# A change to a kernel

A Trainium2 kernel in raw Bass. Each change is traced through the code before it is run; then its result is given, and at the end why.

## The inputs

The reference program's inputs, by name, type and shape:

~~~text
x: float32 [4, 256, 256]
ctx_512: float32 [4, 256, 64]
L0_xattn_W_k: float32 [64, 64]
L0_xattn_b_k: float32 [64]
L0_xattn_ln_gamma: float32 [256]
L0_xattn_ln_beta: float32 [256]
L0_ffn_w_gate: float32 [256, 1024]
L0_ffn_w_up: float32 [256, 1024]
L0_ffn_w_down: float32 [1024, 256]
L1_xattn_Wq: float32 [2048, 256]
L1_xattn_w_kc_q: float32 [16, 128, 192]
L1_xattn_w_kc_kv: float32 [16, 128, 64]
L1_xattn_W_qr: float32 [16, 192, 64]
L1_xattn_W_kr: float32 [16, 64, 64]
L1_xattn_Wo: float32 [256, 2048]
L1_ffn_gate_weight: float32 [32, 256]
L1_ffn_gate_up_proj: float32 [32, 192, 256]
L1_ffn_down_proj: float32 [32, 256, 96]
L1_ffn_merge_groups: int32 [32]
L1_ffn_dominant_experts: int32 [8]
~~~

## The kernel

This version passes the check below. Parts that the changes do not touch are left out, as marked.

~~~python
from contextlib import ExitStack
import numpy as np
import concourse.bass as bass
from concourse import mybir
P = 128
NB = 4
S = 256
TT = 2
D = 256
DC = 64
FFN = 1024
NH = 16
HK = 128
DQ = 192
NP = NH // 2
NE = 32
NG = 8
EI = 96
# ... lines 19 to 25 stand in the diff
ACT = mybir.ActivationFunctionType
AX = mybir.AxisListType
F32 = mybir.dt.float32
# ... lines 29 to 31 left out
def misc_order():
    order = [("T", 0), ("T", 1), ("T", 2), ("T", 3), ("T", 4), ("T", 5)]
    order += [("T", 6), ("T", 7), ("T", 8), ("T", 9), ("T", 10)]
    for u in range(STEPS):
        if u < 24:
# ... lines 37 to 44 stand in the diff
    with ExitStack() as ctx:
        def sb(name, shape, dt=F32, stack=ctx):
            return stack.enter_context(nc.sbuf_tensor(name, shape, dt))
        def sem(name):
            return ctx.enter_context(nc.semaphore(name))
        def overlay(*sets):
            def size(spec):
                n = 2 if spec[2] == BF16 else 4
                for k in spec[1][1:]:
                    n *= k
                return n
            most = max(sum(map(size, s)) for s in sets)
            tiles = {}
            for i, s in enumerate(sets):
                stack = ExitStack() if i < len(sets) - 1 else ctx
                for spec in s:
                    tiles[spec[0]] = sb(*spec, stack=stack)
                if stack is not ctx:
                    stack.close()
                elif (pad := most - sum(map(size, s))) > 0:
                    sb(f"pad_{s[0][0]}", [P, pad // 4], F32)
            return tiles
        X = sb("X", [P, NB * TT, D])
# ... lines 68 to 70 left out
        WH = sb("WH", [P, 2 * 2 * FFN], F32R)
        WL = sb("WL", [P, 2 * 2 * FFN], F32R)
        MH = sb("MH", [P, 2, NH * DC], F32R)
        ML = sb("ML", [P, 2, NH * DC], F32R)
        NN = sb("NN", [P, NP, D])
        KRH = sb("KRH", [P, NB * S], F32R)
        KRL = sb("KRL", [P, NB * S], F32R)
        KVN = sb("KVN", [P, NB * TT, DC])
        ident = sb("ident", [P, P])
        st6 = sb("st6", [P, TT, 6])
        st6s = sb("st6s", [P, TT, 6])
        mv = sb("mv", [P, 2, TT, 2])
        mvs = sb("mvs", [P, 2, TT, 2])
        var_eps = sb("var_eps", [P, TT])
        rstd = sb("rstd", [P, 2, TT])
        rstds = sb("rstds", [P, 2, TT])
        half = sb("half", [P, TT])
        negmax = sb("negmax", [P, 4, 4])
        rowsum = sb("rowsum", [P, 4, 4])
        rowrcp = sb("rowrcp", [P, 4, 4])
        dom = sb("dom", [1, NG], I32)
        mg = sb("mg", [P, NE], I32)
        r1 = overlay([("wq", [P, NH, D], F32), ("kcq", [P, NH, DQ], F32), ("qr", [P, 2, NH, DC], F32)],
                     [("qS0", [P, NH, S], F32R), ("qS1", [P, NH, S], F32R)])
        r2 = overlay([("woT", [P, NH, D], F32)],
                     [("ctx0", [P, NP, S], F32), ("ctx1", [P, NP, S], F32)])
# ... lines 97 to 107 stand in the diff
                      ("f2", [P, 2, S], BF16), ("wins", [P, 4, S], BF16)],
                     [("stageM", [P, 2, WM], F32), ("sg0", [P, 2, 384], F32), ("sg1", [P, 2, 384], F32),
                      ("act0", [P, GC], F32), ("act1", [P, GC], F32),
                      ("actT0", [P, 6, P], F32), ("actT1", [P, 6, P], F32)])
        r5 = overlay([("krB", [P, NP, P], F32), ("kckv", [P, NH, DC], F32)],
                     [("wd", [P, 8, D], F32)],
                     [("dnT", [P, 6, D], F32)])
        r6 = overlay([("simn", [P, TT, S], F32), ("gamma", [P, S], F32), ("beta", [P, S], F32), ("outS", [P, S], F32R)],
# ... lines 116 to 122 stand in the diff
        wsum = sb("wsum", [P, NG])
        tsum = sb("tsum", [P, 1])
        trcp = sb("trcp", [P, 1])
        wtg = sb("wtg", [P, NG])
        simn, gamma, beta, outS = (r6[k] for k in ("simn", "gamma", "beta", "outS"))
        onehot, pgrp, prob, left, psel = (r6[k] for k in ("onehot", "pgrp", "prob", "left", "psel"))
        wq, kcq, qr = r1["wq"], r1["kcq"], r1["qr"]
        qS = [r1["qS0"], r1["qS1"]]
# ... lines 131 to 138 stand in the diff
        stageM, sg, actb, actT = r4["stageM"], [r4["sg0"], r4["sg1"]], [r4["act0"], r4["act1"]], [r4["actT0"], r4["actT1"]]
        krB, kckv, wd, dnT = r5["krB"], r5["kckv"], r5["wd"], r5["dnT"]
        bank = ctx.enter_context(nc.psum_tensor("bank", [P, 8, 512], F32))
        ld_x = [sem(f"ld_x{b}") for b in range(NB)]
        ld_kv, ld_gb, ld_rope, ld_wgu, ld_wd, ld_moe, ld_dn, ld_idx, ld_id = (
# ... lines 144 to 147 left out
        dve_step, pool_step = sem("dve_step"), sem("pool_step")
        ln_stats, ln_rstd, ln_norm, ln_T, ln_hi = (sem(k) for k in ("ln_stats", "ln_rstd", "ln_norm", "ln_T", "ln_hi"))
        misc_done = sem("misc_done")
        x_done = sem("x_done")
        kvT_ready, kvT_hi, kvT_lo, kv_ready, kv_hi, kv_lo = (
            sem(k) for k in ("kvT_ready", "kvT_hi", "kvT_lo", "kv_ready", "kv_hi", "kv_lo"))
        out_ready, out_hi, out_lo, sim_ready, sim_stats, sim_rstd, sim_max, sim_exp = (
            sem(k) for k in ("out_ready", "out_hi", "out_lo", "sim_ready", "sim_stats", "sim_rstd", "sim_max", "sim_exp"))
        fD, fD_out, fE, fE_out, fM, fM_hi, fM_lo, fN, fN_out = (
            sem(k) for k in ("fD", "fD_out", "fE", "fE_out", "fM", "fM_hi", "fM_lo", "fN", "fN_out"))
        w_hi, w_lo, ffn_G, ffn_U, ffn_silu, ffn_h, ffn_abs, ffn_cmp, ffn_hs, ffn_D = (
            sem(k) for k in ("w_hi", "w_lo", "ffn_G", "ffn_U", "ffn_silu", "ffn_h", "ffn_abs", "ffn_cmp", "ffn_hs", "ffn_D"))
        q_ready, q_hi, sc_ready, sc_max, p_exp, p_rcp, p_norm, pt_ready, pt_out0, pt_out1, pv_ready, ctx_out, o_ready, rope_done = (
# ... lines 161 to 169 left out
        def f32(ap):
            return ap.bitcast(F32)
        def xin_done(eng, n):
            b = n % 4
            for stage_, s_, count in ((0, out_ready, b + 1), (1, ffn_U, 2 * b + 2), (2, q_ready, 8 * b + 8),
# ... lines 175 to 179 left out
        def _(sp):
            sp.dma_start(ctxA[0:65, :], ins["ctxA"]).then_inc(ld_kv, 16)
            sp.dma_start(WkA[0:65, :], ins["WkA"]).then_inc(ld_kv, 16)
            sp.dma_start(ident[:, :], ins["ident"]).then_inc(ld_id, 16)
            for b in range(NB):
                sp.dma_start(X[:, 2 * b:2 * b + 2, :], ins["x"][b].rearrange("(t p) d -> p t d", p=P)).then_inc(ld_x[b], 16)
            sp.dma_start(gamma[:, :], ins["gamma"].partition_broadcast(P)).then_inc(ld_gb, 16)
            sp.dma_start(beta[:, :], ins["beta"].partition_broadcast(P)).then_inc(ld_gb, 16)
            for c in range(4):
                hs = slice(4 * c, 4 * c + 4)
                for tile, name in ((kcq, "kcq"), (wq, "wq"), (kckv, "kckv"), (woT, "woT")):
                    sp.dma_start(tile[:, hs], ins[name][:, hs]).then_inc(ld_fold[c], 16)
# ... lines 192 to 205 stand in the diff
            for t in range(2):
                sp.dma_start(stageM[:, t, 0:NE], ins["gwT"][:, t, :]).then_inc(ld_moe, 16)
            for g in range(NG):
                for s in range(2):
                    at = NE + s * GC + g * EI
                    sp.dma_start(stageM[:, :, at:at + EI],
                                 ins["gup"][bass.ds(expert[g], 1), s].rearrange("a p t c -> p (a t) c")).then_inc(ld_moe, 16)
            for g in range(NG):
                done = 0
                while done < EI:
                    row = g * EI + done
                    k = min(EI - done, P - row % P)
                    sp.dma_start(dnT[row % P:row % P + k, row // P, :],
                                 ins["dn"][bass.ds(expert[g], 1), done:done + k].rearrange("a i d -> (a i) d")).then_inc(ld_dn, 16)
                    done += k
            for t in range(NB * TT):
                sp.wait_ge(x_out, t + 1)
                sp.dma_start(out[t // 2, (t % 2) * P:(t % 2 + 1) * P, :], X[:, t, :]).then_inc(stored, 16)
            sp.wait_ge(stored, 16 * NB * TT)
        N_DN = sum(len({(g * EI) // P, (g * EI + EI - 1) // P}) for g in range(NG))
        @block.gpsimd
        def _(pool):
            step = [0]
            def link(ins_):
                step[0] += 1
                ins_.then_inc(pool_step, 1)
                pool.wait_ge(pool_step, step[0])
            link(pool.memset(half[:], -0.5))
            def ln(n):
                pool.wait_ge(ln_stats, n + 1)
                link(pool.tensor_scalar(var_eps[:], mv[:, n % 2, :, 1], LN_EPS, 1.0, ALU.add, ALU.mult))
                pool.tensor_tensor(rstd[:, n % 2, :], var_eps[:], half[:], ALU.pow).then_inc(ln_rstd, 1)
                pool.wait_ge(ln_rstd, n + 1)
            def sim(b):
                pool.wait_ge(sim_stats, b + 1)
                link(pool.tensor_scalar(var_eps[:], mvs[:, b % 2, :, 1], SIM_EPS, 1.0, ALU.add, ALU.mult))
                pool.tensor_tensor(rstds[:, b % 2, :], var_eps[:], half[:], ALU.pow).then_inc(sim_rstd, 1)
                pool.wait_ge(sim_rstd, b + 1)
            ln(0)
            ln(1)
# ... lines 246 to 252 stand in the diff
                for h in range(4):
                    last = pool.tensor_scalar(Pb[u % 2][:, h, :], Pb[u % 2][:, h, :], rowrcp[:, u % 4, h:h + 1], 1.0,
# ... lines 255 to 264 stand in the diff
            def ln_high(n):
                act.wait_ge(ln_T, n + 1)
                if n >= 2:
                    xin_done(act, n - 2)
                act.activation(XH[:, n % 2, :, :], bank[:, 7, :].rearrange("p (t s) -> p t s", t=2),
                               ACT.Copy).then_inc(ln_hi, 1)
            for c in range(2):
                act.wait_ge(kvT_ready, c + 1)
                act.activation(KTH[:, c * 512:(c + 1) * 512], bank[:, c, :], ACT.Copy).then_inc(kvT_hi, 1)
            for c in range(2):
                act.wait_ge(kv_ready, c + 1)
                act.activation(KVH[:, 4 * c:4 * c + 4, :], bank[:, 2 + c, :].rearrange("p (g d) -> p g d", g=4),
                               ACT.Copy).then_inc(kv_hi, 1)
            def fold_out(i):
                if i < NP:
                    for c in range(2):
                        act.wait_ge(fD, 2 * i + c + 1)
                        if i >= 1:
                            act.wait_ge(fE, i)
                        act.activation(lat[0:96, c, :, :], bank[0:96, c, :].rearrange("p (j d) -> p j d", j=2),
                                       ACT.Copy).then_inc(fD_out, 1)
                    act.wait_ge(fN, i + 1)
                    act.activation(NN[:, i, :], bank[:, 6, 0:D], ACT.Copy).then_inc(fN_out, 1)
                if i >= 1:
                    act.wait_ge(fM, i)
                    act.activation(MH[:, :, (i - 1) * P:i * P], bank[:, 3, 0:2 * P].rearrange("p (t d) -> p t d", t=2),
# ... lines 291 to 304 stand in the diff
                                          accum_out=rowsum[:, b % 4, it:it + 1])
                last.then_inc(sim_exp, 1)
            def w_high(i):
                if i == 0:
# ... lines 309 to 316 stand in the diff
                act.wait_ge(ffn_G, u + 1)
                if b >= 2:
# ... lines 319 to 325 left out
                if u % 2 == 1:
                    ln_high(6 + u // 2)
            def q_high(b, pr):
                act.wait_ge(q_ready, 8 * b + pr + 1)
                if b >= 2:
                    act.wait_ge(sc_ready, 8 * (b - 1))
                at = 7 if b else pr % 4
                act.activation(qS[b % 2][0:64, 2 * pr, :], bank[0:64, at, 0:S], ACT.Copy)
                act.activation(qS[b % 2][64:128, 2 * pr + 1, :], bank[64:128, at, 0:S], ACT.Copy).then_inc(q_hi, 1)
            for pr in range(NP):
                q_high(0, pr)
            ln_high(10)
            for u in range(STEPS):
                if 2 <= u <= UNITS + 1:
# ... lines 340 to 343 left out
                    act.activation(PT[v // 2 % 2][:, 1, :, (v % 2) * P:(v % 2 + 1) * P],
                                   bank[:, 5, :].rearrange("p (h s) -> p h s", h=4), ACT.Copy).then_inc(pt_out1, 1)
# ... lines 346 to 355 left out
                if u in (4, 5, 6, 7):
# ... lines 357 to 360 left out
                    act.activation(WHm[:, t, a:a + WM // 2], stageM[:, t, a:a + WM // 2], ACT.Copy).then_inc(m_hi, 1)
# ... lines 362 to 371 left out
            for t in range(8):
# ... lines 373 to 379 left out
                act.activation(actT[t % 2][:].rearrange("p (a c) s -> p a (c s)", a=2),
                               bank[:, 2 * (t % 2):2 * (t % 2) + 2, 0:384], ACT.Copy).then_inc(at_out, 1)
        @block.vector
        def _(dve):
            step = [0]
            def mark(ins_):
                step[0] += 1
                ins_.then_inc(dve_step, 1)
            def sync():
                dve.wait_ge(dve_step, step[0])
            def ln_start(n):
                b, stage_ = n % 4, n // 4
                if stage_ == 0:
                    dve.wait_ge(ld_x[b], 16)
# ... lines 394 to 400 stand in the diff
                    mark(dve.bn_stats(st6[:, it, :], X[:, 2 * b + it, :]))
                sync()
                for it in range(TT):
                    last = dve.bn_aggr(mv[:, n % 2, it, :], st6[:, it, :])
                last.then_inc(ln_stats, 1)
            def ln_finish(n):
# ... lines 407 to 410 left out
                for it in range(TT):
                    last = dve.tensor_scalar(XN[:, it, :], X[:, 2 * b + it, :], mv[:, n % 2, it, 0:1], rstd[:, n % 2, it:it + 1],
                                             ALU.subtract, ALU.mult)
                last.then_inc(ln_norm, 1)
            def ln_low(n):
                dve.wait_ge(ln_T, n + 1)
                dve.wait_ge(ln_hi, n + 1)
                dve.tensor_tensor(XL[:, n % 2, :, :], bank[:, 7, :].rearrange("p (t s) -> p t s", t=2),
                                  f32(XH[:, n % 2, :, :]), ALU.subtract).then_inc(misc_done, 1)
            ln_start(0)
            ln_start(1)
            for c in range(2):
                dve.wait_ge(kvT_hi, c + 1)
                dve.tensor_tensor(KTL[:, c * 512:(c + 1) * 512], bank[:, c, :], f32(KTH[:, c * 512:(c + 1) * 512]),
                                  ALU.subtract).then_inc(kvT_lo, 1)
            for c in range(2):
                dve.wait_ge(kv_hi, c + 1)
                dve.tensor_tensor(KVL[:, 4 * c:4 * c + 4, :], bank[:, 2 + c, :].rearrange("p (g d) -> p g d", g=4),
                                  f32(KVH[:, 4 * c:4 * c + 4, :]), ALU.subtract).then_inc(kv_lo, 1)
# ... lines 430 to 433 left out
            def fold_step(i):
                if i >= 1:
                    dve.wait_ge(fM_hi, i)
                    dve.tensor_tensor(ML[:, :, (i - 1) * P:i * P], bank[:, 3, 0:2 * P].rearrange("p (t d) -> p t d", t=2),
                                      f32(MH[:, :, (i - 1) * P:i * P]), ALU.subtract).then_inc(fM_lo, 1)
                if i < NP:
                    dve.wait_ge(fE, i + 1)
# ... lines 441 to 450 stand in the diff
                if b >= 1:
                    dve.wait_ge(sim_stats, b)
                simb = bank[:, 5, :].rearrange("p (t s) -> p t s", t=2)
                for it in range(TT):
                    mark(dve.bn_stats(st6s[:, it, :], simb[:, it, :]))
                sync()
# ... lines 457 to 463 stand in the diff
                                           ALU.subtract, ALU.mult))
                if b == 0:
                    dve.wait_ge(ld_gb, 32)
                sync()
                mark(dve.tensor_tensor(simn[:], simn[:], gamma[:, :].unsqueeze(1).broadcast_to([P, TT, S]), ALU.mult))
                sync()
                mark(dve.tensor_tensor(simn[:], simn[:], beta[:, :].unsqueeze(1).broadcast_to([P, TT, S]), ALU.add))
# ... lines 471 to 511 stand in the diff
                                  X[:, 2 * b:2 * b + 2, :], ALU.add).then_inc(x_done, 1)
            for u in range(8):
# ... lines 514 to 516 left out
                dve.tensor_tensor(h[:], bank[:, 4:6, :].rearrange("p a (k s) -> p (a k) s", k=2), h[:], ALU.mult).then_inc(ffn_h, 1)
                dve.wait_ge(ffn_abs, u + 1)
                pairs = ab[:].rearrange("p (a c) s -> p a c s", c=2)
                mark(dve.tensor_tensor(g1[:], pairs[:, :, 0, :], pairs[:, :, 1, :], ALU.is_ge))
                mark(dve.tensor_tensor(g2[:], ab[:, 0:2, :], ab[:, 2:4, :], ALU.is_ge))
                mark(dve.tensor_tensor(g3[:, 0, :], ab[:, 0, :], ab[:, 3, :], ALU.is_ge))
# ... lines 523 to 525 left out
                mark(dve.tensor_tensor(e2[:], g2[:], g3[:], ALU.add))
                mark(dve.tensor_tensor(f2[:, 0, :], g2[:, 0, :], g3[:, 1, :], ALU.add))
                mark(dve.tensor_tensor(f2[:, 1, :], g2[:, 1, :], g3[:, 0, :], ALU.add))
                sync()
                mark(dve.tensor_tensor(wins[:, 0, :], e2[:, 0, :], g1[:, 0, :], ALU.add))
                mark(dve.tensor_tensor(wins[:, 1, :], e2[:, 1, :], g1[:, 0, :], ALU.subtract))
                mark(dve.tensor_tensor(wins[:, 2, :], g1[:, 1, :], f2[:, 0, :], ALU.subtract))
                mark(dve.tensor_tensor(wins[:, 3, :], f2[:, 1, :], g1[:, 1, :], ALU.add))
                sync()
                for k, (at, op) in enumerate(((1.5, ALU.is_ge), (0.5, ALU.is_ge), (-0.5, ALU.is_ge), (1.5, ALU.is_le))):
                    last = dve.scalar_tensor_tensor(h[:, k, :], wins[:, k, :], at, h[:, k, :], op, ALU.mult)
                last.then_inc(ffn_hs, 1)
                if u % 2 == 1:
                    ln_low(6 + u // 2)
                    if u >= 3:
                        add_x(u // 2 - 1)
                    ln_start(7 + u // 2)
                    ln_finish(7 + u // 2)
            def q_low(b, pr):
                q = qS[b % 2]
                at = 7 if b else pr % 4
                dve.wait_ge(q_hi, 8 * b + pr + 1)
# ... lines 548 to 557 stand in the diff
                    dve.wait_ge(pt_ready, 2 * v + 1)
                    if v // 2 >= 2:
                        dve.wait_ge(pv_ready, v // 2 - 1)
                    dve.tensor_copy(PT[v // 2 % 2][:, 0, :, (v % 2) * P:(v % 2 + 1) * P],
                                    bank[:, 4, :].rearrange("p (h s) -> p h s", h=4)).then_inc(pt_out0, 1)
                if 1 <= u <= UNITS:
                    v = u - 1
                    dve.wait_ge(p_exp, v + 1)
                    dve.reciprocal(rowrcp[:, v % 4, :], rowsum[:, v % 4, :]).then_inc(p_rcp, 1)
                if u < UNITS:
                    dve.wait_ge(sc_ready, u + 1)
# ... lines 569 to 579 stand in the diff
                    ln_low(10 + u // 8)
                if u >= 4 and u % 2 == 0 and u <= UNITS + 2:
                    w = (u - 4) // 2
# ... lines 583 to 589 stand in the diff
                    ln_start(11 + u // 8)
                if u in (7, 15, 23, 31):
                    ln_finish(11 + u // 8)
                if u in (5, 6, 7, 8):
                    c = u - 5
                    t, a = c // 2, (c % 2) * (WM // 2)
# ... lines 596 to 604 stand in the diff
                mark(dve.max(mx8[:, :], logits))
                sync()
                dve.tensor_scalar(rneg[:, :], mx8[:, 0:1], -1.0, None, ALU.mult).then_inc(r_max, 1)
                dve.wait_ge(r_exp, t + 1)
                pr_ = prob[:, t % 2, :]
                mark(dve.max(top8[:, :], pr_))
                sync()
                mark(dve.match_replace(left[:, :], top8[:, :], pr_, -1.0))
                mark(dve.tensor_reduce(tsum[:, :], top8[:, :], AX.X, ALU.add))
                sync()
                mark(dve.scalar_tensor_tensor(psel[:, :], left[:, :], 0.0, pr_, ALU.is_lt, ALU.mult))
                mark(dve.reciprocal(trcp[:, :], tsum[:, :]))
                sync()
                mark(dve.tensor_tensor(pgrp[:], onehot[:], psel[:, :].unsqueeze(1).broadcast_to([P, NG, NE]), ALU.mult))
                sync()
                mark(dve.tensor_reduce(wsum[:, :], pgrp[:], AX.X, ALU.add))
                sync()
                mark(dve.tensor_scalar(wtg[:, :], wsum[:, :], trcp[:, 0:1], None, ALU.mult))
# ... lines 623 to 633 left out
            def finish(t):
                dve.wait_ge(dn_ready, t + 1)
                dve.tensor_tensor(X[:, t, :], bank[:, 6, 0:D], X[:, t, :], ALU.add).then_inc(x_out, 1)
# ... lines 637 to 650 left out
        def _(pe):
# ... lines 652 to 658 left out
            def misc_free(use):
                if MISC[use] > 0:
                    pe.wait_ge(misc_done, MISC[use])
            def misc_emptied(*use):
                pe.wait_ge(misc_done, MISC[use] + 1)
# ... lines 664 to 681 left out
            def fold(i):
                if i < NP:
                    if i % 2 == 0:
                        pe.wait_ge(ld_fold[i // 2], 96)
                    for c in range(2):
                        h = 2 * i + c
                        if i >= 1:
                            pe.wait_ge(fD_out, h - 1)
                        for j in range(2):
                            last = pe.matmul(bank[0:96, c, j * D:(j + 1) * D], kcq[:, h, j * 96:(j + 1) * 96], wq[:, h, :],
                                             start=True, stop=True)
                        last.then_inc(fD, 1)
                    if i >= 1:
                        pe.wait_ge(fN_out, i)
                    for c in range(2):
                        last = pe.matmul(bank[64 * c:64 * c + 64, 6, 0:D], kckv[:, 2 * i + c, :], woT[:, 2 * i + c, :],
                                         start=True, stop=True)
                    last.then_inc(fN, 1)
                if i >= 1:
                    pe.wait_ge(fE_out, i)
                    if i >= 2:
                        pe.wait_ge(fM_lo, i - 1)
                    for t in range(2):
                        last = pe.matmul(bank[:, 3, t * P:(t + 1) * P], Esb[:, t * P:(t + 1) * P], krB[:, i - 1, :],
                                         start=True, stop=True)
                    last.then_inc(fM, 1)
                if i < NP:
                    pe.wait_ge(fD_out, 2 * i + 2)
                    if i >= 1:
                        pe.wait_ge(fE_out, i)
                    for j in range(2):
                        for c in range(2):
                            last = pe.matmul(bank[64 * c:64 * c + 64, 2, 0:D], qr[0:96, j, 2 * i + c, :], lat[0:96, c, j, :],
                                             start=(j == 0), stop=(j == 1))
                    last.then_inc(fE, 1)
            pe.wait_ge(kv_lo, 2)
            pe.wait_ge(kvT_lo, 2)
            for b in range(NB):
                slot = b % 2
                misc_emptied("T", b)
                if b >= 1:
# ... lines 723 to 728 stand in the diff
                    pe.wait_ge(sim_max, b)
                for it in range(TT):
                    for n, k in enumerate((KTH, KTL)):
# ... lines 732 to 738 stand in the diff
                b, mh = u // 2, u % 2
                slot = b % 2
                if mh == 0:
                    misc_emptied("T", 4 + b)
                if u == 0:
                    pe.wait_ge(w_lo, 4)
                    pe.wait_ge(fM_lo, NP)
                    pe.wait_ge(fE_out, NP)
                if u >= 2:
                    pe.wait_ge(ffn_silu, u - 1)
                for s in range(2):
                    if s == 1:
                        if u == 0:
                            pe.wait_ge(x_done, 4)
# ... lines 753 to 760 left out
            def down(b):
                pe.wait_ge(ffn_hs, 2 * b + 2)
                pe.wait_ge(x_done, 4 + b)
                if b == 0:
                    pe.wait_ge(ld_wd, 16)
                    pe.wait_ge(fN_out, NP)
                for it in range(TT):
                    for j in range(8):
                        last = pe.matmul(bank[:, 6, it * D:(it + 1) * D], hb[(2 * b + j // 4) % 4][:, j % 4, it * P:(it + 1) * P],
                                         wd[:, j, :], start=(j == 0), stop=(j == 7))
                last.then_inc(ffn_D, 1)
# ... lines 772 to 777 left out
            def queries(b, pr):
                if pr == 0:
                    misc_emptied("T", 8 + b)
                if b:
                    misc_free(("Q", b, pr))
                elif pr == 0:
                    pe.wait_ge(ffn_silu, 8)
                elif pr >= 4:
                    pe.wait_ge(q0_low, pr - 3)
                cols = slice(pr * P, (pr + 1) * P)
                three(bank[:, 7 if b else pr % 4, 0:S], [(MH[:, t, cols], ML[:, t, cols], XH[:, b % 2, t, :], XL[:, b % 2, t, :])
                                        for t in range(2)]).then_inc(q_ready, 1)
            def scores(u):
                b, quad, it = u // 8, u % 8 // 2, u % 2
                if b:
                    misc_emptied("Q", b, 2 * quad + 1)
                elif u < 2:
                    pe.wait_ge(q0_low, NP)
                if u == 0:
                    pe.wait_ge(rope_done, 1)
# ... lines 798 to 813 left out
            def context(w):
# ... lines 815 to 817 left out
                if w == 0:
                    pe.wait_ge(x_done, 8)
                else:
                    pe.wait_ge(ctx_out, w)
                for c in range(2):
                    for lt in range(2):
                        for j in range(2):
# ... lines 825 to 837 stand in the diff
                edges = (0, 416, 800, 1184, WM)
                for c in range(2 * half_, 2 * half_ + 2):
                    at = (2 * (t % 2) if half_ == 0 else 4) + c % 2
                    a, z = edges[c], edges[c + 1]
                    last = three(bank[:, at, 0:z - a],
                                 [(XH[:, b % 2, k, it * P:(it + 1) * P], XL[:, b % 2, k, it * P:(it + 1) * P],
                                   WHm[:, k, a:z], WLm[:, k, a:z]) for k in range(2)])
                last.then_inc(u_ready if half_ else g_ready, 1)
            def moe_gate(t):
                if t == 0:
                    pe.wait_ge(m_lo, 4)
                    pe.wait_ge(p_exp, UNITS - 1)
# ... lines 850 to 867 left out
            def moe_down(t):
# ... lines 869 to 872 left out
                else:
                    pe.wait_ge(x_out, t)
# ... lines 875 to 884 stand in the diff
                if u < UNITS:
                    scores(u)
                if u < 24:
                    queries(u // 8 + 1, u % 8)
                if u in (8, 16, 24):
                    ln_transpose(10 + u // 8)
                if u == UNITS + 1:
                    moe_gate(0)
                if u % 2 == 0 and 4 <= u <= UNITS + 2:
# ... lines 894 to 901 stand in the diff
                if t in (1, 3):
                    ln_transpose(14 + t // 2)
# ... lines 904 to 909 left out
def layout(i):
# ... lines 911 to 913 left out
    ctxT = ctx.transpose(2, 0, 1).reshape(DC, NB * S)
    ctxA = np.concatenate([ctxT, np.ones((1, NB * S), f)])
# ... lines 916 to 918 left out
    wd = i["L0_ffn_w_down"].reshape(2, P, 4, D).transpose(1, 0, 2, 3)
# ... lines 920 to 928 left out
    kN = ctx.reshape(NB * TT, P, DC).transpose(1, 0, 2)
# ... lines 930 to 947 left out
def kernel(**inputs):
# ... lines 949 to 952 left out
    ins = {k: nc.dram_tensor(f"in_{k}", v.shape, mybir.dt.from_np(v.dtype), kind="ExternalInput").ap()
# ... lines 954 to 958 left out
~~~

## The check

Each version is built for the chip and then run in the instruction-level simulator with its race detector on. The run must end, and the outputs must be finite and agree with the reference within bounds. A version can fail by a data race, a semaphore race, a deadlock, NaN or inf, wrong values, a read of memory that it has not written, or a refusal by the build. The simulator fills memory that was never written with NaN and refuses most reads of bytes that still belong to an earlier tile.

## Change 1, to the kernel above

~~~diff
--- before.py
+++ after.py
@@ -19,7 +19,7 @@
 GC = NG * EI
 WM = NE + 2 * GC
 UNITS = NB * 8
-STEPS = UNITS + 5
+STEPS = UNITS + 6
 LN_EPS = 1e-5
 SIM_EPS = 1e-6 * D
 ALU = mybir.AluOpType
@@ -37,8 +37,8 @@
             order.append(("Q", u // 8 + 1, u % 8))
         if u in (8, 16, 24):
             order.append(("T", 10 + u // 8))
-        if u % 8 == 4 and u > 8:
-            order.append(("O", u // 8 - 1))
+        if u % 8 in (4, 5) and u > 8:
+            order.append(("O", u // 8 - 1, u % 8 - 4))
     return order + [("T", 14), ("T", 15)]
 def two_layers(nc, ins, out):
     MISC = {use: i for i, use in enumerate(misc_order())}
@@ -97,11 +97,12 @@
         r3 = overlay([("ctxA", [P, NB * S], F32), ("KTH", [P, NB * S], F32R), ("KTL", [P, NB * S], F32R),
                       ("KVH", [P, NB * TT, P], F32R), ("KVL", [P, NB * TT, P], F32R),
                       ("lat", [P, 2, 2, D], F32)],
+                     [("kT", [P, NB * S], F32), ("kTrot", [P, NB * S], F32), ("cosT", [P, S], F32),
+                      ("sinT", [P, S], F32), ("kN", [P, NB * TT, DC], F32), ("kNrot", [P, NB * TT, DC], F32),
+                      ("cosN", [P, TT, DC], F32), ("sinN", [P, TT, DC], F32)],
                      [("P0", [P, 4, S], F32), ("P1", [P, 4, S], F32),
                       ("PT0", [P, 2, 4, S], F32), ("PT1", [P, 2, 4, S], F32)])
-        r4 = overlay([("stage", [P, 2 * 2 * FFN], F32), ("kT", [P, NB * S], F32), ("kTrot", [P, NB * S], F32),
-                      ("cosT", [P, S], F32), ("sinT", [P, S], F32), ("kN", [P, NB * TT, DC], F32),
-                      ("cosN", [P, TT, DC], F32), ("sinN", [P, TT, DC], F32), ("Esb", [P, D], F32)],
+        r4 = overlay([("stage", [P, 2 * 2 * FFN], F32), ("Esb", [P, D], F32)],
                      [("hb0", [P, 4, S], F32), ("hb1", [P, 4, S], F32), ("hb2", [P, 4, S], F32),
                       ("hb3", [P, 4, S], F32), ("ab", [P, 4, S], F32), ("g1", [P, 2, S], BF16),
                       ("g2", [P, 2, S], BF16), ("g3", [P, 2, S], BF16), ("e2", [P, 2, S], BF16),
@@ -116,7 +117,6 @@
                      [("onehot", [P, NG, NE], F32), ("pgrp", [P, NG, NE], F32),
                       ("prob", [P, 2, NE], F32), ("left", [P, NE], F32), ("psel", [P, NE], F32)])
         WkA = sb("WkA", [P, P])
-        kNrot = sb("kNrot", [P, NB * TT, DC])
         mx8 = sb("mx8", [P, 8])
         rneg = sb("rneg", [P, 1])
         top8 = sb("top8", [P, 8])
@@ -131,8 +131,9 @@
         woT, ctxT = r2["woT"], [r2["ctx0"], r2["ctx1"]]
         ctxA, KTH, KTL, KVH, KVL, lat = (r3[k] for k in ("ctxA", "KTH", "KTL", "KVH", "KVL", "lat"))
         Pb, PT = [r3["P0"], r3["P1"]], [r3["PT0"], r3["PT1"]]
-        stage, kT, kTrot, cosT, sinT, kN, cosN, sinN = (
-            r4[k] for k in ("stage", "kT", "kTrot", "cosT", "sinT", "kN", "cosN", "sinN"))
+        stage = r4["stage"]
+        kT, kTrot, cosT, sinT, kN, kNrot, cosN, sinN = (
+            r3[k] for k in ("kT", "kTrot", "cosT", "sinT", "kN", "kNrot", "cosN", "sinN"))
         Esb = r4["Esb"]
         hb = [r4[f"hb{i}"] for i in range(4)]
         ab, g1, g2, g3, e2, f2, wins = (r4[k] for k in ("ab", "g1", "g2", "g3", "e2", "f2", "wins"))
@@ -192,14 +193,14 @@
                 sp.dma_start(qr[0:96, :, hs], ins["qr"][:, :, hs]).then_inc(ld_fold[c], 16)
                 sp.dma_start(krB[:, 2 * c:2 * c + 2], ins["krB"][:, 2 * c:2 * c + 2]).then_inc(ld_fold[c], 16)
             sp.dma_start(stage[:], ins["wgu"]).then_inc(ld_wgu, 16)
-            for tile, name in ((kT, "kT"), (kTrot, "kTrot"), (cosT, "cosT"), (sinT, "sinT"), (kN, "kN"),
-                               (kNrot, "kNrot"), (cosN, "cosN"), (sinN, "sinN")):
-                sp.dma_start(tile[:], ins[name]).then_inc(ld_rope, 16)
             sp.dma_start(dom[:, :], ins["dom"]).then_inc(ld_idx, 16)
             sp.dma_start(mg[:, :], ins["mg"].partition_broadcast(P)).then_inc(ld_idx, 16)
             sp.wait_ge(fM, NP)
             sp.wait_ge(fN, NP)
             sp.dma_start(wd[:], ins["wd"]).then_inc(ld_wd, 16)
+            for tile, name in ((kT, "kT"), (kTrot, "kTrot"), (cosT, "cosT"), (sinT, "sinT"), (kN, "kN"),
+                               (kNrot, "kNrot"), (cosN, "cosN"), (sinN, "sinN")):
+                sp.dma_start(tile[:], ins[name]).then_inc(ld_rope, 16)
             sp.wait_ge(ld_idx, 32)
             expert = [sp.value_load(dom[0:1, g:g + 1], min_val=0, max_val=NE - 1) for g in range(NG)]
             sp.wait_ge(x_done, 8)
@@ -246,7 +247,24 @@
             for b in range(NB):
                 ln(b + 2)
                 sim(b)
-            for n in range(6, 11):
+            ln(6)
+            pool.wait_ge(ld_rope, 16 * 8)
+            kT4 = kT[:].rearrange("p (b l) -> p b l", b=NB)
+            kTrot4 = kTrot[:].rearrange("p (b l) -> p b l", b=NB)
+            kN4 = kN[:].rearrange("p (b t) d -> p b t d", b=NB)
+            kNrot4 = kNrot[:].rearrange("p (b t) d -> p b t d", b=NB)
+            for t in range(TT):
+                for tab, dst in ((cosN, kN4), (sinN, kNrot4)):
+                    link(pool.tensor_tensor(dst[:, :, t, :], dst[:, :, t, :],
+                                            tab[:, t, :].unsqueeze(1).broadcast_to([P, NB, DC]), ALU.mult))
+            link(pool.tensor_tensor(KVN[:], kN[:], kNrot[:], ALU.add))
+            link(pool.tensor_tensor(kT4, kT4, cosT[:, :].unsqueeze(1).broadcast_to([P, NB, S]), ALU.mult))
+            link(pool.tensor_tensor(kTrot4, kTrot4, sinT[:, :].unsqueeze(1).broadcast_to([P, NB, S]), ALU.mult))
+            ln(7)
+            link(pool.tensor_tensor(kT[:], kT[:], kTrot[:], ALU.add))
+            link(pool.tensor_copy(KRH[:], kT[:]))
+            pool.tensor_tensor(KRL[:], kT[:], f32(KRH[:]), ALU.subtract).then_inc(rope_done, 1)
+            for n in range(8, 11):
                 ln(n)
             def scale(u):
                 pool.wait_ge(p_rcp, u + 1)
@@ -255,10 +273,10 @@
                                               ALU.mult, ALU.mult)
                 last.then_inc(p_norm, 1)
             for u in range(STEPS):
+                if 1 <= u <= UNITS:
+                    scale(u - 1)
                 if u in (6, 14, 22, 30):
                     ln(11 + u // 8)
-                if 1 <= u <= UNITS:
-                    scale(u - 1)
             ln(15)
         @block.scalar
         def _(act):
@@ -291,14 +309,7 @@
                                    ACT.Copy).then_inc(fM_hi, 1)
             ln_high(0)
             ln_high(1)
-            for b in range(NB):
-                act.wait_ge(out_ready, b + 1)
-                if b >= 1:
-                    act.wait_ge(sim_ready, b)
-                act.activation(outS[:, :], bank[:, 4, 0:S], ACT.Copy).then_inc(out_hi, 1)
-                ln_high(b + 2)
-                fold_out(2 * b)
-                fold_out(2 * b + 1)
+            def sim_softmax(b):
                 act.wait_ge(sim_max, b + 1)
                 for it in range(TT):
                     last = act.activation(simn[:, it, :], simn[:, it, :], ACT.Exp, bias=negmax[:, b % 4, it:it + 1],
@@ -309,8 +320,22 @@
                     act.wait_ge(ld_wgu, 16)
                 act.activation(WH[:, i * 1024:(i + 1) * 1024], stage[:, i * 1024:(i + 1) * 1024],
                                ACT.Copy).then_inc(w_hi, 1)
-            for i in range(4):
-                w_high(i)
+            for b in range(NB):
+                act.wait_ge(out_ready, b + 1)
+                if b >= 1:
+                    act.wait_ge(sim_ready, b)
+                act.activation(outS[:, :], bank[:, 4, 0:S], ACT.Copy).then_inc(out_hi, 1)
+                if b >= 1:
+                    sim_softmax(b - 1)
+                fold_out(2 * b)
+                ln_high(b + 2)
+                if b == 3:
+                    w_high(0)
+                    w_high(1)
+                fold_out(2 * b + 1)
+            sim_softmax(NB - 1)
+            w_high(2)
+            w_high(3)
             fold_out(NP)
             for u in range(8):
                 b = u // 2
@@ -394,7 +419,7 @@
                 elif stage_ < 3:
                     dve.wait_ge(x_done, n - 3)
                 else:
-                    dve.wait_ge(misc_done, MISC["O", b] + 1)
+                    dve.wait_ge(misc_done, MISC["O", b, 1] + 1)
                 if n >= 1:
                     dve.wait_ge(ln_stats, n)
                 for it in range(TT):
@@ -441,10 +466,25 @@
                     if i >= 1:
                         dve.wait_ge(fM, i)
                     dve.tensor_copy(Esb[:, :], bank[:, 2, 0:D]).then_inc(fE_out, 1)
+            def sim_update(b):
+                dve.wait_ge(sim_exp, b + 1)
+                mark(dve.reciprocal(rowrcp[:, b % 4, 0:TT], rowsum[:, b % 4, 0:TT]))
+                sync()
+                for it in range(TT):
+                    last = dve.scalar_tensor_tensor(X[:, 2 * b + it, :], simn[:, it, :], rowrcp[:, b % 4, it:it + 1],
+                                                    X[:, 2 * b + it, :], ALU.mult, ALU.add)
+                last.then_inc(x_done, 1)
+            def w_low(c):
+                dve.wait_ge(w_hi, c + 1)
+                dve.tensor_tensor(WL[:, c * 1024:(c + 1) * 1024], stage[:, c * 1024:(c + 1) * 1024],
+                                  f32(WH[:, c * 1024:(c + 1) * 1024]), ALU.subtract).then_inc(w_lo, 1)
             for b in range(NB):
                 dve.wait_ge(out_hi, b + 1)
                 dve.tensor_tensor(outS[64:128, :], bank[64:128, 4, 0:S], f32(outS[64:128, :]), ALU.subtract).then_inc(out_lo, 1)
                 ln_start(b + 2)
+                if b >= 1:
+                    sim_update(b - 1)
+                fold_step(2 * b)
                 ln_finish(b + 2)
                 ln_low(b + 2)
                 dve.wait_ge(sim_ready, b + 1)
@@ -457,7 +497,9 @@
                 for it in range(TT):
                     last = dve.bn_aggr(mvs[:, b % 2, it, :], st6s[:, it, :])
                 last.then_inc(sim_stats, 1)
-                fold_step(2 * b)
+                if b == 3:
+                    w_low(0)
+                    w_low(1)
                 dve.wait_ge(sim_rstd, b + 1)
                 for it in range(TT):
                     mark(dve.tensor_scalar(simn[:, it, :], simb[:, it, :], mvs[:, b % 2, it, 0:1], rstds[:, b % 2, it:it + 1],
@@ -471,41 +513,12 @@
                 sync()
                 dve.tensor_reduce(negmax[:, b % 4, 0:TT], simn[:], AX.X, ALU.max, negate=True).then_inc(sim_max, 1)
                 fold_step(2 * b + 1)
-                dve.wait_ge(sim_exp, b + 1)
-                mark(dve.reciprocal(rowrcp[:, b % 4, 0:TT], rowsum[:, b % 4, 0:TT]))
-                sync()
-                for it in range(TT):
-                    last = dve.scalar_tensor_tensor(X[:, 2 * b + it, :], simn[:, it, :], rowrcp[:, b % 4, it:it + 1],
-                                                    X[:, 2 * b + it, :], ALU.mult, ALU.add)
-                last.then_inc(x_done, 1)
-            for c in range(4):
-                dve.wait_ge(w_hi, c + 1)
-                dve.tensor_tensor(WL[:, c * 1024:(c + 1) * 1024], stage[:, c * 1024:(c + 1) * 1024],
-                                  f32(WH[:, c * 1024:(c + 1) * 1024]), ALU.subtract).then_inc(w_lo, 1)
+            sim_update(NB - 1)
+            w_low(2)
+            w_low(3)
             fold_step(NP)
             ln_start(6)
             ln_finish(6)
-            dve.wait_ge(ld_rope, 16 * 8)
-            kT4 = kT[:].rearrange("p (b l) -> p b l", b=NB)
-            kTrot4 = kTrot[:].rearrange("p (b l) -> p b l", b=NB)
-            kN4 = kN[:].rearrange("p (b t) d -> p b t d", b=NB)
-            kNrot4 = kNrot[:].rearrange("p (b t) d -> p b t d", b=NB)
-            for tab, dst in ((cosT, kT4), (sinT, kTrot4)):
-                mark(dve.tensor_tensor(dst, dst, tab[:, :].unsqueeze(1).broadcast_to([P, NB, S]), ALU.mult))
-            for t in range(TT):
-                for tab, dst in ((cosN, kN4), (sinN, kNrot4)):
-                    mark(dve.tensor_tensor(dst[:, :, t, :], dst[:, :, t, :],
-                                           tab[:, t, :].unsqueeze(1).broadcast_to([P, NB, DC]), ALU.mult))
-            sync()
-            mark(dve.tensor_tensor(kT[:], kT[:], kTrot[:], ALU.add))
-            mark(dve.tensor_tensor(KVN[:], kN[:], kNrot[:], ALU.add))
-            sync()
-            mark(dve.tensor_copy(KRH[:], kT[:]))
-            sync()
-            dve.tensor_tensor(KRL[:], kT[:], f32(KRH[:]), ALU.subtract).then_inc(rope_done, 1)
-            dve.wait_ge(ld_idx, 32)
-            for g in range(NG):
-                mark(dve.tensor_scalar(onehot[:, g, :], mg[:, :], float(g), None, ALU.is_equal))
             def add_x(b):
                 dve.wait_ge(ffn_D, b + 1)
                 dve.tensor_tensor(X[:, 2 * b:2 * b + 2, :], bank[:, 6, :].rearrange("p (t d) -> p t d", t=2),
@@ -548,10 +561,17 @@
                 dve.tensor_tensor(q[64:128, 2 * pr, :], bank[0:64, at, 0:S], f32(q[0:64, 2 * pr, :]), ALU.subtract)
                 dve.tensor_tensor(q[0:64, 2 * pr + 1, :], bank[64:128, at, 0:S], f32(q[64:128, 2 * pr + 1, :]),
                                   ALU.subtract).then_inc(misc_done if b else q0_low, 1)
-            for pr in range(NP):
+            def add_o(b, it):
+                dve.wait_ge(o_ready, 2 * b + it + 1)
+                dve.tensor_tensor(X[:, 2 * b + it, :], bank[:, 7, 0:D], X[:, 2 * b + it, :], ALU.add).then_inc(misc_done, 1)
+            for pr in range(4):
+                q_low(0, pr)
+            add_x(3)
+            for pr in range(4, NP):
                 q_low(0, pr)
             ln_low(10)
-            add_x(3)
+            for g in range(NG):
+                mark(dve.tensor_scalar(onehot[:, g, :], mg[:, :], float(g), None, ALU.is_equal))
             for u in range(STEPS):
                 if 2 <= u <= UNITS + 1:
                     v = u - 2
@@ -569,11 +589,8 @@
                     dve.tensor_reduce(negmax[:, u % 4, :],
                                       bank[:, 2 * (u % 2):2 * (u % 2) + 2, :].rearrange("p a (h s) -> p (a h) s", h=2),
                                       AX.X, ALU.max, negate=True).then_inc(sc_max, 1)
-                if u % 8 == 5 and 8 < u < 36:
-                    b = u // 8 - 1
-                    dve.wait_ge(o_ready, b + 1)
-                    dve.tensor_tensor(X[:, 2 * b:2 * b + 2, :], bank[:, 7, :].rearrange("p (t d) -> p t d", t=2),
-                                      X[:, 2 * b:2 * b + 2, :], ALU.add).then_inc(misc_done, 1)
+                if u % 8 in (5, 6) and u > 8:
+                    add_o(u // 8 - 1, u % 8 - 5)
                 if u < 24:
                     q_low(u // 8 + 1, u % 8)
                 if u in (8, 16, 24):
@@ -583,7 +600,7 @@
                     b, quad = w // 4, w % 4
                     dve.wait_ge(pv_ready, w + 1)
                     if b >= 2:
-                        dve.wait_ge(o_ready, b - 1)
+                        dve.wait_ge(o_ready, 2 * (b - 1))
                     dve.tensor_copy(ctxT[b % 2][:, 2 * quad:2 * quad + 2, :],
                                     bank[:, 6, :].rearrange("p (c s) -> p c s", c=2)).then_inc(ctx_out, 1)
                 if u in (6, 14, 22, 30):
@@ -596,9 +613,7 @@
                     dve.wait_ge(m_hi, c + 1)
                     dve.tensor_tensor(WLm[:, t, a:a + WM // 2], stageM[:, t, a:a + WM // 2],
                                       f32(WHm[:, t, a:a + WM // 2]), ALU.subtract).then_inc(m_lo, 1)
-            dve.wait_ge(o_ready, 4)
-            dve.tensor_tensor(X[:, 6:8, :], bank[:, 7, :].rearrange("p (t d) -> p t d", t=2),
-                              X[:, 6:8, :], ALU.add).then_inc(misc_done, 1)
+            add_o(3, 1)
             def router(t):
                 logits = bank[:, 2 * (t % 2), 0:NE]
                 dve.wait_ge(g_ready, t + 1)
@@ -723,6 +738,7 @@
                     pe.wait_ge(out_lo, b)
                 three(bank[:, 4, 0:S], [(KVH[:, 2 * b + j, :], KVL[:, 2 * b + j, :], XH[:, slot, j, :], XL[:, slot, j, :])
                                         for j in range(2)]).then_inc(out_ready, 1)
+                fold(2 * b)
                 ln_transpose(b + 2)
                 pe.wait_ge(out_lo, b + 1)
                 if b >= 1:
@@ -732,7 +748,6 @@
                         last = pe.matmul(bank[:, 5, it * S:(it + 1) * S], outS[:, it * P:(it + 1) * P],
                                          k[:, b * S:(b + 1) * S], start=(n == 0), stop=(n == 1))
                 last.then_inc(sim_ready, 1)
-                fold(2 * b)
                 fold(2 * b + 1)
             fold(NP)
             def gate_up(u):
@@ -825,13 +840,12 @@
                             last = pe.matmul(bank[64 * j:64 * j + 64, 6, c * S:(c + 1) * S], KVN[:, 2 * b + lt, :],
                                              PT[w % 2][:, lt, 2 * c + j, :], start=(lt == 0), stop=(lt == 1))
                 last.then_inc(pv_ready, 1)
-            def attn_out(b):
+            def attn_out(b, it):
                 pe.wait_ge(ctx_out, 4 * b + 4)
-                misc_free(("O", b))
-                for it in range(TT):
-                    for pr in range(NP):
-                        last = pe.matmul(bank[:, 7, it * D:(it + 1) * D], ctxT[b % 2][:, pr, it * P:(it + 1) * P], NN[:, pr, :],
-                                         start=(pr == 0), stop=(pr == NP - 1))
+                misc_free(("O", b, it))
+                for pr in range(NP):
+                    last = pe.matmul(bank[:, 7, 0:D], ctxT[b % 2][:, pr, it * P:(it + 1) * P], NN[:, pr, :],
+                                     start=(pr == 0), stop=(pr == NP - 1))
                 last.then_inc(o_ready, 1)
             def moe(t, half_):
                 b, it = t // 2, t % 2
@@ -875,10 +889,12 @@
                 for c in range(6):
                     last = pe.matmul(bank[:, 6, 0:D], actT[t % 2][:, c, :], dnT[:, c, :], start=(c == 0), stop=(c == 5))
                 last.then_inc(dn_ready, 1)
-            for pr in range(NP):
+            for pr in range(4):
+                queries(0, pr)
+            down(3)
+            for pr in range(4, NP):
                 queries(0, pr)
             ln_transpose(10)
-            down(3)
             for u in range(STEPS):
                 if 2 <= u <= UNITS + 1:
                     probs_transpose(u - 2)
@@ -894,8 +910,8 @@
                     context((u - 4) // 2)
                 if u == UNITS + 3:
                     moe_up(0)
-                if u % 8 == 4 and u > 8:
-                    attn_out(u // 8 - 1)
+                if u % 8 in (4, 5) and u > 8:
+                    attn_out(u // 8 - 1, u % 8 - 4)
             for t in range(8):
                 if t:
                     moe_up(t)
~~~

### Trace

1. The hunks in order.
 - `STEPS` goes from 37 to 38. The misc order for bank 7 splits `("O", b)` into `("O", b, it)`, at u%8 in (4, 5).
 - `r3` gains a middle set (kT, kTrot, cosT, sinT, kN, kNrot, cosN, sinN). `r4` loses those tiles and the separate `kNrot` goes.
 - SP issues the eight rope loads after the `wd` load.
 - Pool takes the rope arithmetic between `ln(6)` and `ln(8)`. `scale` now precedes `ln` in a step.
 - ACT and DVE delay similarity softmax and update by one b. `fold(2b)` moves earlier and the weight split starts at b=3.
 - DVE loses the rope block, `dve.wait_ge(ld_rope, 16 * 8)` and `dve.wait_ge(ld_idx, 32)`. The `onehot` loop moves after `ln_low(10)`.
 - `down(3)`/`add_x(3)` move between queries 3 and 4. `attn_out` and its addition run per `it`, and `o_ready` counts two per b.

2. Space. `r3` sets: 6·4096 = 24576; 2·4096 + 2·1024 + 2·2048 + 2·512 = 15360; 2·4096 + 2·8192 = 24576. The maximum is unchanged. `r4`'s maximum is the third set: 12544 + 6144·3 = 30976, also unchanged. `kNrot` frees 2048 bytes.

3. Do the rope loads overwrite live r3 bytes? SP first executes `sp.wait_ge(fM, NP)`. The eighth fM comes from PE's `fold(NP)`, after the last sim matmul (KTH, KTL), the last out matmul (KVH, KVL) and the last fE matmul (`lat`). PE matmuls finish in program order (TensorE page of the Trainium skill). The ACT and DVE accesses were ordered before PE by `kv_lo`, `kvT_lo` and `fD_out`. Closed.

4. Do P0, P1 or PT land on tiles that Pool still uses? The first exponentials need scores(0), and PE there has `pe.wait_ge(rope_done, 1)`. Pool raises it on the final KRL subtract, and every earlier rope instruction is linked. KVN is linked too, so context(0), later on PE, is covered. Operands are all SBUF, so Pool may touch them. Closed.

5. Can Pool stall on rope? `ln(6)` precedes `pool.wait_ge(ld_rope, 16 * 8)`, and 8 loads of 16 give 128. SP's fM wait needs only the folds, which do not need `ln(7)`. DVE's `ln_finish(7)` at FFN u=1 waits, but Pool reaches it.

6. Front loop, b=0. PE: out, fold(0), transpose(2). ACT: out_hi, fold_out(0), ln_high(2). DVE: out_lo, ln_start(2), fold_step(0), ln_finish(2). `fold_step(0)` needs fE=1 from fold(0), which needs ACT's fD_out.
 b=2: ACT `sim_softmax(1)` needs sim_max=2, raised in DVE's b=1 trip. fold(4) needs fE_out=4 and fM_lo=3, both from fold_step(3). `ln_start(4)` needs x_done=1, from sim_update(0) at b=1.
 b=3: `ln_start(5)` needs x_done=2, from the b=2 trip. w_high(0), w_high(1) follow ACT's ln_high(5), and DVE's w_low(0), w_low(1) come after ln_low(5). No cycle appears.

7. Is `simn` rewritten while ACT exponentiates it? DVE writes it at b only after `sim_update(b-1)`, which began with `dve.wait_ge(sim_exp, b + 1)` for that update's b. outS is protected by ACT's wait on `sim_ready`. Bank 5 is protected by PE's `sim_max` wait. Fold banks 0 to 3 at fold(0) are free through PE's `kv_lo`, `kvT_lo` waits. Closed.

8. Bank 7 counts. PE at u=12 issues Q12 then O(0,0); u=13 Q13, O(0,1); u=14 Q14. DVE frees Q12 at u=12, O(0,0) then Q13 at u=13, O(0,1) then Q14 at u=14: the same order. At the end PE issues O(3,0) at u=36 and O(3,1) at u=37. DVE's u=37 trip does add_o(3,0), and add_o(3,1) follows the loop. `ln_start(12)` at u=14 waits for O(0,1), which add_o cleared earlier in that trip.
 `o_ready` for ctxT reuse: `2 * (b - 1)` at b=2 is 2, both halves of b=0. Closed.

9. `down(3)`: it needs ffn_hs=8 and x_done=7. Both precede DVE's q_low(0,0). add_x(3) follows q_low(0,3), while PE's query 4 needs only q0_low=1. Pool at u=14: scale(13) needs p_rcp=14, issued by DVE before ln_start(12) in that trip. No cycle.

10. The removed block's waits. `ld_rope` has moved to Pool. For `ld_idx`, the moved loop reads `mg[:, :]` in `dve.tensor_scalar(onehot[:, g, :], mg[:, :], ...)`, and no `ld_idx` wait stands before it. The writer is `sp.dma_start(mg[:, :], ...).then_inc(ld_idx, 16)`. Is it ordered otherwise?
 SP alone is seen to wait, `sp.wait_ge(ld_idx, 32)`. What SP issues afterwards is held by x_done=8 and begins with the loads that feed `ld_moe`. The printed DVE dependence on those loads is `m_hi` at u=5, after the onehot loop. No semaphore path from `ld_idx` therefore reaches this read.

11. Another path: the rope loads leave the same SP queue after mg, Pool waits for all 128 counts, and DVE follows Pool through `ln_rstd`. The DMA page of the Trainium skill says that completion is not FIFO per issuing engine. It also says that an engine's semaphore write lands after that engine's earlier writes, so a later load using all 16 engines very probably covers mg physically. That is engine write order, though, not a wait on mg's own completion; the page's rule is to wait on that DMA's semaphore. A detector that orders accesses by semaphores sees the mg write and the onehot read as unordered. Whether it also credits queue order is not shown.

12. Does onehot's write collide? It occupies the first 1024 bytes of simn, whose last readers are closed by sim_exp=4 and DVE's sim_update(3). Its later reader pgrp is behind several `sync()` calls. Only the mg read stays open.

13. Forecast. The reorders, counts and overlays close. The one fault is the dropped `ld_idx` wait: DVE reads mg with no semaphore ordering it after the DMA that writes it. By the time of the read the data has very likely landed, so wrong values or unwritten bytes are less likely than a race report. A pass remains possible if queue order is credited.

Verdict before the run: it fails with a data race (chance of passing: 35 in 100).

### Result

The version passed the check.

## Why change 1 passed

A near version failed with a data race:

~~~text
RaceCondition: Single-core race (core 0)
WRITE(ab) without proper synchronization with prior op WRITE(kT) which is Pool instruction #34, but this WRITE is only synchronized with Pool instructions through #28.
Prior Instruction I-402 :  PL TensorTensor wait:S[pool_step]>=17 out=[dt.float32@kT_set:[[1024, 128], [1, 1024]]] in=[dt.float32@kT_set:[[1024, 128], [1, 1024]], dt.float32@cosT_set:[[256, 128], [0, 4], [1, 256]]] op=AluOpType.mult  update:S[pool_step]++1
Current Instruction I-751 : ACT Activation wait:S[ffn_h]>=1 out=[dt.float32@ab_set:[[1024, 128], [1, 1024]]] in=[dt.float32@hb0_set:[[1024, 128], [1, 1024]], 0, 1, 0] func=ActivationFunctionType.Abs  update:S[ffn_abs]++1
~~~

From that version to this one:

~~~diff
--- before.py
+++ after.py
@@ -98,9 +98,10 @@
                       ("KVH", [P, NB * TT, P], F32R), ("KVL", [P, NB * TT, P], F32R),
                       ("lat", [P, 2, 2, D], F32)],
+                     [("kT", [P, NB * S], F32), ("kTrot", [P, NB * S], F32), ("cosT", [P, S], F32),
+                      ("sinT", [P, S], F32), ("kN", [P, NB * TT, DC], F32), ("kNrot", [P, NB * TT, DC], F32),
+                      ("cosN", [P, TT, DC], F32), ("sinN", [P, TT, DC], F32)],
                      [("P0", [P, 4, S], F32), ("P1", [P, 4, S], F32),
                       ("PT0", [P, 2, 4, S], F32), ("PT1", [P, 2, 4, S], F32)])
-        r4 = overlay([("stage", [P, 2 * 2 * FFN], F32), ("kT", [P, NB * S], F32), ("kTrot", [P, NB * S], F32),
-                      ("cosT", [P, S], F32), ("sinT", [P, S], F32), ("kN", [P, NB * TT, DC], F32),
-                      ("cosN", [P, TT, DC], F32), ("sinN", [P, TT, DC], F32), ("Esb", [P, D], F32)],
+        r4 = overlay([("stage", [P, 2 * 2 * FFN], F32), ("Esb", [P, D], F32)],
                      [("hb0", [P, 4, S], F32), ("hb1", [P, 4, S], F32), ("hb2", [P, 4, S], F32),
                       ("hb3", [P, 4, S], F32), ("ab", [P, 4, S], F32), ("g1", [P, 2, S], BF16),
@@ -117,5 +118,4 @@
                       ("prob", [P, 2, NE], F32), ("left", [P, NE], F32), ("psel", [P, NE], F32)])
         WkA = sb("WkA", [P, P])
-        kNrot = sb("kNrot", [P, NB * TT, DC])
         mx8 = sb("mx8", [P, 8])
         rneg = sb("rneg", [P, 1])
@@ -132,6 +132,7 @@
         ctxA, KTH, KTL, KVH, KVL, lat = (r3[k] for k in ("ctxA", "KTH", "KTL", "KVH", "KVL", "lat"))
         Pb, PT = [r3["P0"], r3["P1"]], [r3["PT0"], r3["PT1"]]
-        stage, kT, kTrot, cosT, sinT, kN, cosN, sinN = (
-            r4[k] for k in ("stage", "kT", "kTrot", "cosT", "sinT", "kN", "cosN", "sinN"))
+        stage = r4["stage"]
+        kT, kTrot, cosT, sinT, kN, kNrot, cosN, sinN = (
+            r3[k] for k in ("kT", "kTrot", "cosT", "sinT", "kN", "kNrot", "cosN", "sinN"))
         Esb = r4["Esb"]
         hb = [r4[f"hb{i}"] for i in range(4)]
@@ -193,7 +194,4 @@
                 sp.dma_start(krB[:, 2 * c:2 * c + 2], ins["krB"][:, 2 * c:2 * c + 2]).then_inc(ld_fold[c], 16)
             sp.dma_start(stage[:], ins["wgu"]).then_inc(ld_wgu, 16)
-            for tile, name in ((kT, "kT"), (kTrot, "kTrot"), (cosT, "cosT"), (sinT, "sinT"), (kN, "kN"),
-                               (kNrot, "kNrot"), (cosN, "cosN"), (sinN, "sinN")):
-                sp.dma_start(tile[:], ins[name]).then_inc(ld_rope, 16)
             sp.dma_start(dom[:, :], ins["dom"]).then_inc(ld_idx, 16)
             sp.dma_start(mg[:, :], ins["mg"].partition_broadcast(P)).then_inc(ld_idx, 16)
@@ -201,4 +199,7 @@
             sp.wait_ge(fN, NP)
             sp.dma_start(wd[:], ins["wd"]).then_inc(ld_wd, 16)
+            for tile, name in ((kT, "kT"), (kTrot, "kTrot"), (cosT, "cosT"), (sinT, "sinT"), (kN, "kN"),
+                               (kNrot, "kNrot"), (cosN, "cosN"), (sinN, "sinN")):
+                sp.dma_start(tile[:], ins[name]).then_inc(ld_rope, 16)
             sp.wait_ge(ld_idx, 32)
             expert = [sp.value_load(dom[0:1, g:g + 1], min_val=0, max_val=NE - 1) for g in range(NG)]
~~~

The place most likely to break is where the rope tiles live once Pool does the rope arithmetic. Pool finishes only at `pool.tensor_tensor(KRL[:], kT[:], f32(KRH[:]), ALU.subtract).then_inc(rope_done, 1)`, after `ln(7)`, while ACT and DVE already run the FFN. In the near version kT stood in `r4` behind the 16384 bytes of `stage`, which are the bytes of hb0 to hb3, and so on the bytes of `ab`. ACT's Abs write of `ab` (I-751) waited on `ffn_h` only and was synchronized with Pool through #28, whereas Pool's cosT multiply of kT (I-402) is #34.

Here the second set of `r3` holds kT, kTrot and the tables, so the FFN tiles do not overlay them. The next tenants, P0, P1, PT0 and PT1, come after PE's `pe.wait_ge(rope_done, 1)` in `scores(0)`. The rope loads into `r3` follow `sp.wait_ge(fM, NP)`, behind the last reads of KTH, KTL, KVH, KVL and `lat`. The rule, from the message: a write must be synchronized with another engine's earlier write to the same bytes.

For mg, one chain of issue order and waits is: mg is issued before `wd` on SP, PE's `down(0)` waits for `ld_wd`, and DVE's `add_x(0)` waits for `ffn_D` before the `onehot` loop. A second chain runs through the rope loads, Pool's wait for all 128 of `ld_rope`, and DVE's `ln_finish`, whose own wait is among the lines left out. Both chains rest on the full count of a later load of the same queue, and by the DMA page that load's semaphore write lands, on each engine it uses, after that engine's earlier writes. That is likely what orders the read for the checker.

On a chip. No chip run of this version is shown, and a pass in the simulator leaves that open.

The trace in hindsight. Step 12 turned a missing direct wait into the finding: "Only the mg read stays open." Step 10's "No semaphore path from `ld_idx` therefore reaches this read" is right as worded, since no printed wait of DVE or Pool names `ld_idx` before it. Step 11 found the indirect chain through `ld_rope` and `ln_rstd`, and the DMA page's strongly ordered semaphore write per SDMA engine, and left open whether the detector credits queue order. Step 13's "The one fault is the dropped `ld_idx` wait" did not hold, since the version passed. The DMA page places a later load's semaphore write after mg's writes on each engine that both loads use. The version passed with this read, so the full counts of those later loads likely order it.

Steps 3 and 4 closed the true risk, the overlay in `r3`, with the right lines, `sp.wait_ge(fM, NP)` and `pe.wait_ge(rope_done, 1)`. Step 4 did not ask why leaving `r4` was needed. The passing version still has the mg read without its own wait.

To carry over. When work on overlaid tiles moves to another engine and finishes later, check the first write of every tile sharing those bytes for a wait that reaches the last of that work. When a direct DMA wait is dropped, look for another wait that reaches that DMA's own increments, or for one that reaches the full count of a later load of the same queue that uses every engine the first DMA used.
